# A change to a kernel

A Trainium2 kernel in raw Bass. Each change is traced through the code before it is run; then its result is given, and at the end why.

## The inputs

From the reference program:

~~~python
kernel_name = 'mk_adj_preln_d1_adj_r2_5d7581'
_drawn_inputs = setup_inputs
def setup_inputs(seed: int=0):
    np.random.seed(seed)
    _w = jnp.asarray
    def _rec_inputs():
        import jax
        import jax.numpy as jnp
        _gk = jax.random.key(seed)
        x = 7.22e-05 + 1 * jax.random.normal(jax.random.fold_in(_gk, 1), (64, 128, 512), jnp.float32)
        _a = jax.random.bernoulli(jax.random.fold_in(_gk, 2), 0.03125, (128, 128))
        _a = jnp.logical_or(_a, jnp.swapaxes(_a, -1, -2))
        _a = jnp.logical_or(_a, jnp.eye(128, dtype=bool))
        _af = _a.astype(jnp.float32)
        _af = _af * jax.random.uniform(jax.random.fold_in(_gk, 3), (128, 128), jnp.float32, 0.05, 0.108252)
        adj = _af
        return (x, adj)
    x, adj = _rec_inputs()
    def _L0_gnn_setup():
        import jax, jax.numpy as jnp
        import numpy as np
        def _ada_gcn(xn, weight, bias):
            N, B, L = xn.shape
            x_norm = xn / jnp.maximum(jnp.linalg.norm(xn, axis=-1, keepdims=True), 1e-12)
            mean_sim = jnp.einsum('nbl,mbl->nm', x_norm, x_norm) / B
            k = max(int(N * 0.3), 1)
            _, idx = jax.lax.top_k(mean_sim, k + 1)
            rows = jnp.arange(N)[:, None]
            non_self = idx != rows
            order = jnp.cumsum(non_self.astype(jnp.int32), axis=1) - 1
            keep = non_self & (order < k)
            mask = jnp.zeros((N, N), dtype=bool).at[jnp.broadcast_to(rows, idx.shape), idx].set(keep)
            A = jnp.where(mask, mean_sim, jnp.zeros((), mean_sim.dtype))
            deg = A.sum(axis=0)
            dinv = jnp.where(deg > 0, jax.lax.rsqrt(deg), jnp.zeros((), deg.dtype))
            An = dinv[:, None] * A * dinv[None, :]
            xw = jnp.einsum('nbl,lo->nbo', xn, weight)
            out = jnp.einsum('sd,sbl->dbl', An, xw) + bias
            return out
        key = jax.random.key(seed)
        k1, k2 = jax.random.split(key)
        B, L, N = (32, 128, 512)
        x = jax.random.normal(k1, (B, L, N), dtype=jnp.float32)
        limit = float(np.sqrt(6.0 / (L + L)))
        weight = jax.random.uniform(k2, (L, L), dtype=jnp.float32, minval=-limit, maxval=limit)
        bias = jnp.zeros((L,), dtype=jnp.float32)
        return {'x': x, 'weight': weight, 'bias': bias}
    _L0_gnn_all = _L0_gnn_setup()
    _L0_gnn_in = {k: v for k, v in _L0_gnn_all.items() if k in ('bias',)}
    del _L0_gnn_all
    return {'x': x, 'adj': adj, 'L0_gnn_bias': _L0_gnn_in['bias']}
def setup_inputs(seed=0):
    import zlib
    import numpy as np
    out = dict(_drawn_inputs(seed))
    spreads = {'L0_gnn_bias': (0.0, 0.1)}
    factors = {}
    for name, (base, spread) in spreads.items():
        noise = np.random.default_rng([zlib.crc32(name.encode()), seed]).standard_normal(out[name].shape)
        drawn = base * np.exp(spread * noise) if base else spread * noise
        out[name] = jnp.asarray(drawn.astype(out[name].dtype))
    for name, factor in factors.items():
        out[name] = (out[name] * factor).astype(out[name].dtype)
    return out
~~~

## The kernel

This version passes the check below. Parts that the changes do not touch are left out, as marked.

~~~python
import math
import concourse.bass as bass
from concourse import mybir
from contextlib import ExitStack
def normal_quantile(share):
    low, high = -8.0, 8.0
    for _ in range(60):
        z = (low + high) / 2
        if (1.0 + math.erf(z / math.sqrt(2.0))) / 2 < share:
            low = z
        else:
            high = z
    return (low + high) / 2
def adaptive_gcn_block(nc: bass.Bass, x: bass.AP, adj: bass.AP, bias: bass.AP, out: bass.AP):
    f32, f16, bf16, i32 = mybir.dt.float32, mybir.dt.float16, mybir.dt.bfloat16, mybir.dt.int32
    ALU = mybir.AluOpType
    ACT = mybir.ActivationFunctionType
    AX_X = mybir.AxisListType.X
    B, L, N = x.shape
    P = 128
    NC = N // P
    G = 2
    NS = 4
    NG = B // G
    LEAD = 3
    NQ = G * NC + G
    TOP = max(int(N * 0.3), 1)
    EPS = 1e-5
    XN_SCALE = 2.0 ** 14
    SIM_SCALE = 1.0 / (XN_SCALE * XN_SCALE * B)
    W_SCALE = 2.0 ** 13
    XW_SCALE = 2.0 ** 3
    NORM_SCALE = XW_SCALE / (XN_SCALE * W_SCALE)
    DINV_SCALE = 2.0 ** 6
    TOP_BIT = 29
    PICK = 16
    GOAL = TOP - PICK // 2
    QUANTILE = normal_quantile(1.0 - GOAL / (N - 1))
    DENSITY = N * math.exp(-QUANTILE * QUANTILE / 2) / math.sqrt(2 * math.pi)
    GAINS = (0.9, 0.8, 0.7)
    SEGS = 4
    EARLY = 20
    EARLY_FLAG, EARLY_KEPT, EARLY_DEG, EARLY_ROW = 15, 14, 17, 18
    MIX_BANKS = 4
    x_v = x.rearrange("(g j) l n -> g l j n", j=G)
    out_v = out.rearrange("(g j) l n -> g l j n", j=G)
    ctx = ExitStack()
    with ctx:
        def sb(name, shape, dt=f32):
            return ctx.enter_context(nc.sbuf_tensor(name, shape, dt))
        def pb(name):
            return ctx.enter_context(nc.psum_tensor(name, [P, N], f32))
        def sem(name):
            return ctx.enter_context(nc.semaphore(name))
        parts = sb("parts", [P, B, 2, N], f16)
        x_ring = sb("x_ring", [P, NS, G, N])
        h_ring = sb("h_ring", [P, NS, G, N])
        squares = sb("squares", [P, 4, N])
        squares_lo = sb("squares_lo", [P, 4, N], f16)
        wide = sb("wide", [P, 4, N])
        sim = sb("sim", [P, NC, N])
        an_hi = sb("an_hi", [P, NC, N], f16)
        an_lo = sb("an_lo", [P, NC, N], f16)
        ident = sb("ident", [P, P])
        ones = sb("ones", [P, 1])
        ones_hi = sb("ones_hi", [P, 1], bf16)
        ones_lo = sb("ones_lo", [P, 1], f16)
# ... lines 68 to 91 left out
        piece_largest = sb("piece_largest", [P, NC, SEGS, 8])
        piece_least = sb("piece_least", [P, NC])
        missed = sb("missed", [P, NC])
        largest = sb("largest", [P, NC, PICK])
        one_hot = sb("one_hot", [P, NC, PICK - 1])
        picked = sb("picked", [P, 2, NC, PICK - 1])
        value = sb("value", [P, 2, NC])
        unsure = sb("unsure", [P, NC + 1])
        unsure_rows = sb("unsure_rows", [1, 1], i32)
# ... lines 101 to 107 left out
        adjacency = h_ring[:, 0:2].rearrange("p s g n -> p (s g) n")
# ... lines 109 to 115 left out
        an_scale = sb("an_scale", [P, 1])
# ... lines 117 to 119 left out
        small = pb("small")
# ... lines 121 to 140 left out
        lo_ready = sem("lo_ready")
        dve_step = sem("dve_step")
        norm_scaled = sem("norm_scaled")
        gram_done = sem("gram_done")
        w_max_ready = sem("w_max_ready")
        w_row_ready = sem("w_row_ready")
        w_split_ready = sem("w_split_ready")
        act_evac = sem("act_evac")
        dve_evac = sem("dve_evac")
        turned = sem("turned")
        sim_full = sem("sim_full")
        sim_ready = sem("sim_ready")
        row_std_ready = sem("row_std_ready")
        unsure_ready = sem("unsure_ready")
        unsure_summed = sem("unsure_summed")
        redo_step = sem("redo_step")
        kept_first = sem("kept_first")
        kept_split = sem("kept_split")
        kept = sem("kept")
        row_means = sem("row_means")
        deg_summed = sem("deg_summed")
        deg_taken = sem("deg_taken")
        deg_root_ready = sem("deg_root_ready")
        dinv_ready = sem("dinv_ready")
        dinv_row_ready = sem("dinv_row_ready")
        an_wide = sem("an_wide")
        an_hi_ready = sem("an_hi_ready")
        an_ready = sem("an_ready")
        scale_ready = sem("scale_ready")
        xw_ready = sem("xw_ready")
        xw_wide = sem("xw_wide")
        xw_hi = sem("xw_hi")
        xw_lo = sem("xw_lo")
        x_again = [sem(f"x_again{i}") for i in range(NS)]
        mixed = sem("mixed")
        scaled = sem("scaled")
        added = sem("added")
        stored = [sem(f"stored{i}") for i in range(NS)]
        def upper_half(t, k):
            return t[:, k].bitcast(bf16).rearrange("p (n h) -> p n h", h=2)[:, :, 1]
        block = ctx.enter_context(nc.Block())
        @block.sync
        def _(sp):
            def load(g, slot):
                sp.dma_start(x_ring[:, slot], x_v[g]).then_inc(x_loaded[slot], 16)
            load(0, 0)
            sp.dma_start(w[:], adj).then_inc(s_w_in, 16)
            sp.dma_start(bias_t[:], bias.rearrange("(l a) -> l a", a=1)).then_inc(s_w_in, 16)
            for slot in range(1, NS):
                load(slot, slot)
            with sp.Fori(1, NG // NS) as p:
                for slot in range(NS):
                    g = p * NS + slot
                    sp.wait_ge(h_ready, (g - NS + 1) * G)
                    load(g, slot)
            def load_again(g, slot):
                sp.dma_start(x_ring[:, slot], x_v[g]).then_inc(x_again[slot], 16)
# ... lines 198 to 200 left out
            def store(g, slot):
                sp.wait_ge(added, (g + 1) * G)
                sp.dma_start(out_v[g], h_ring[:, slot]).then_inc(stored[slot], 16)
# ... lines 204 to 212 left out
        def _(pool):
# ... lines 214 to 217 left out
            nc.gpsimd.iota(order[:], pattern=[[1, PICK]], base=1, channel_multiplier=0,
                           allow_small_or_imprecise_dtypes=True)
            def first_half(q, i):
                if 0 <= i - 1 < NG:
# ... lines 222 to 233 left out
                if LEAD <= i - 1 < NG + LEAD:
                    pool.wait_ge(inv_ready, q)
                    nc.gpsimd.tensor_tensor(
                        node_norm[:, bass.ds((q - 1 - LEAD) * G, G), :].rearrange("p b c -> p (b c)"),
                        power[:, (i - 1) % 4, 0:G * NC], inv[:, (i - 1) % NS, 0:G * NC],
                        ALU.mult).then_inc(norm_kept, 1)
            for q in range(1, 5):
                first_half(q, q)
# ... lines 242 to 254 left out
            def xw_lo_part(b, k):
                pool.wait_ge(xw_hi, b + 1)
                nc.gpsimd.tensor_tensor(parts[:, b, 1, :], wide[:, k], parts[:, b, 0, :],
                                        ALU.subtract).then_inc(xw_lo, 1)
            def add_x(b, i):
                u, j = (i // G) % NS, i % G
                if j == 0:
                    pool.wait_ge(x_again[u], (b - u * G) * 2 + 16)
                pool.wait_ge(scaled, b + 1)
                y = h_ring[:, u, j, :]
                nc.gpsimd.tensor_tensor(y, y, x_ring[:, u, j, :], ALU.add).then_inc(added, 1)
            for b in range(EARLY):
                if b == EARLY_KEPT:
                    for i in range(2):
                        pool.wait_ge(kept_first, i + 1)
                        nc.gpsimd.tensor_tensor(adjacency_lo[:, i], adjacency[:, i], upper_half(adjacency, i),
                                                ALU.subtract).then_inc(kept_split, 1)
# ... lines 272 to 281 left out
        def _(act):
            act.wait_ge(s_memset, 1)
            def first_half(q, i):
                def relu(j):
                    b, u = (q - 1) * G + j, (i - 1) % NS
                    if j == 0:
                        act.wait_ge(ln_ready, q)
                    if i - 1 >= NS:
                        act.wait_ge(wide_ready, b + 1 - NS * G)
                    nc.scalar.activation(h_ring[:, u, j], x_ring[:, u, j], ACT.Relu, bias=shift[:, u, j:j + 1],
                                         scale=inv[:, u, G * NC + j:G * NC + j + 1]).then_inc(h_ready, 1)
                def square(j):
                    b, u = (q - 1) * G + j, (i - 1) % NS
                    act.wait_ge(h_ready, b + 1)
                    if i - 1 >= 2:
                        act.wait_ge(summed, b - 3)
                    nc.scalar.activation(squares[:, (u * G + j) % 4], h_ring[:, u, j],
                                         ACT.Square).then_inc(square_ready, 1)
                def hi_part(j):
                    b = (q - 4) * G + j
                    act.wait_ge(wide_ready, b + 1)
                    nc.scalar.activation(parts[:, b, 0, :], wide[:, ((i - 4) * G + j) % 4],
                                         ACT.Copy).then_inc(hi_ready, 1)
                new, old = 0 <= i - 1 < NG, 0 <= i - 4 < NG
                if new:
                    relu(0)
                if i < NG + LEAD:
                    act.wait_ge(power_ready, q + 1)
                    nc.scalar.activation(root[:, i % 2], power[:, i % 4], ACT.Sqrt).then_inc(root_ready, 1)
                if new:
# ... lines 312 to 316 left out
                    square(1)
                if old:
                    hi_part(1)
            for q in range(5):
                first_half(q, q)
            with act.Fori(5, 33, 4) as q:
                for i in range(5, 9):
                    first_half(q + (i - 5), i)
            for q in range(33, NG + 4):
                first_half(q, q)
            act.wait_ge(gram_done, 1)
            nc.scalar.activation(squares[:, 3], cross[:], ACT.Copy,
                                 scale=SIM_SCALE).then_inc(act_evac, 1)
            nc.scalar.activation(sim[:, 0, P:N], gram[0][:, P:N], ACT.Copy, scale=SIM_SCALE).then_inc(act_evac, 1)
            act.wait_ge(row_means, 1)
            nc.scalar.activation(row_std[:], row_mean[:, :, 1], ACT.Sqrt).then_inc(row_std_ready, 1)
            act.wait_ge(norm_scaled, 1)
            def early_scale(b):
                act.wait_ge(xw_ready, b + 1)
                if b >= 4:
                    act.wait_ge(xw_lo, b - 3)
                for c in range(NC):
                    last = nc.scalar.activation(wide[:, b % 4, c * P:(c + 1) * P], bank[b % 2][:, c * P:(c + 1) * P],
                                                ACT.Copy, scale=node_norm[:, b, c:c + 1])
                last.then_inc(xw_wide, 1)
            def xw_hi_part(b, k):
                act.wait_ge(xw_wide, b + 1)
                nc.scalar.activation(parts[:, b, 0, :], wide[:, k], ACT.Copy).then_inc(xw_hi, 1)
            early_scale(0)
            for b in range(1, EARLY):
                if b == EARLY_DEG:
                    act.wait_ge(deg_taken, 1)
                    nc.scalar.activation(deg_root[:], deg[:], ACT.Sqrt).then_inc(deg_root_ready, 1)
                early_scale(b)
                xw_hi_part(b - 1, (b - 1) % 4)
            xw_hi_part(EARLY - 1, (EARLY - 1) % 4)
            act.wait_ge(scale_ready, 1)
            for c in range(NC):
                act.wait_ge(an_wide, c + 1)
                nc.scalar.activation(an_hi[:, c], sim[:, c], ACT.Copy, scale=an_scale[:]).then_inc(an_hi_ready, 1)
            def scale_and_bias(b, i):
                u, j = (i // G) % NS, i % G
                if i >= NS * G and j == 0:
                    act.wait_ge(stored[u], (b - u * G) * 2)
                act.wait_ge(mixed, b + 1)
                nc.scalar.activation(h_ring[:, u, j], gram[i % MIX_BANKS][:], ACT.Identity,
                                     bias=bias_t[:], scale=out_scale[:]).then_inc(scaled, 1)
            def second_half(b, i):
                if i + EARLY < B:
                    xw_hi_part(b + EARLY, (i + EARLY) % 4)
                scale_and_bias(b, i)
            for b in range(8):
                second_half(b, b)
            with act.Fori(1, 5) as p:
                for i in range(8, 16):
                    second_half(p * 8 + (i - 8), i)
            for b in range(40, B):
                second_half(b, b)
        @block.vector
        def _(dve):
            def rsqrt_newton(v, approx_root, t, result, sems, count):
                def first():
                    nc.vector.reciprocal(t[:, 0], approx_root).then_inc(sems[0], 1)
                def second():
                    dve.wait_ge(sems[0], count)
                    nc.vector.scalar_tensor_tensor(out=t[:, 1], in0=v, scalar=-0.5, in1=t[:, 0],
                                                   op0=ALU.mult, op1=ALU.mult).then_inc(sems[1], 1)
                def third():
                    dve.wait_ge(sems[1], count)
                    nc.vector.tensor_tensor(t[:, 2], t[:, 1], t[:, 0], ALU.mult).then_inc(sems[2], 1)
                def fourth():
                    dve.wait_ge(sems[2], count)
                    return nc.vector.scalar_tensor_tensor(out=result, in0=t[:, 2], scalar=1.5, in1=t[:, 0],
                                                          op0=ALU.add, op1=ALU.mult)
                return first, second, third, fourth
            def bn_stats(q, i, j):
                if j == 0:
                    dve.wait_ge(x_loaded[i % NS], load_count(q, i))
                return nc.vector.bn_stats(stats[:, i % 2, j], x_ring[:, i % NS, j])
            def load_count(q, i):
                return (q - i % NS) * (16 // NS) + 16
            def first_half(q, i):
# ... lines 399 to 401 left out
                def unit_vectors(j):
                    b, u = (q - 4) * G + j, (i - 4) % NS
                    dve.wait_ge(bcast_ready, b + 1)
                    if i - 4 >= 2:
                        dve.wait_ge(lo_ready, b - 3)
                    nc.vector.scalar_tensor_tensor(out=wide[:, (u * G + j) % 4], in0=h_ring[:, u, j], scalar=XN_SCALE,
                                                   in1=bank[j][:], op0=ALU.mult, op1=ALU.mult).then_inc(wide_ready, 1)
                live = i < NG + LEAD
                if 0 <= i - 2 < NG:
# ... lines 411 to 450 left out
                if i < NG:
                    nc.vector.scalar_tensor_tensor(out=shift[:, i % NS], in0=mean_var[:, i % 4, :, 0], scalar=-1.0,
                                                   in1=inv[:, i % NS, var_cols], op0=ALU.mult,
                                                   op1=ALU.mult).then_inc(ln_ready, 1)
                if i + 1 < NG:
                    for j in range(G):
# ... lines 457 to 462 left out
            nc.vector.tensor_reduce(w_t[:, 0:1], w[:], axis=AX_X, op=ALU.max,
                                    apply_absolute_value=True).then_inc(w_max_ready, 1)
            dve.wait_ge(w_row_ready, 1)
            nc.vector.reduce_max(w_t[:, 1:2], bank[1][:, 0:P], AX_X).then_inc(dve_step, 1)
            dve.wait_ge(dve_step, 1)
            nc.vector.tensor_scalar_max(w_t[:, 2:3], w_t[:, 1:2], 2.0 ** -100).then_inc(dve_step, 1)
            dve.wait_ge(dve_step, 2)
            nc.vector.tensor_single_scalar(w_top[:].bitcast(i32), w_t[:, 2:3].bitcast(i32), 0x7F800000,
                                           ALU.bitwise_and).then_inc(dve_step, 1)
            dve.wait_ge(dve_step, 3)
            nc.vector.reciprocal(w_t[:, 3:4], w_top[:]).then_inc(dve_step, 1)
            dve.wait_ge(dve_step, 4)
            nc.vector.tensor_scalar(w[:], w[:], w_t[:, 3:4], W_SCALE, ALU.mult, ALU.mult).then_inc(dve_step, 1)
            dve.wait_ge(dve_step, 5)
            nc.vector.tensor_copy(w_hi[:], w[:]).then_inc(dve_step, 1)
            dve.wait_ge(dve_step, 6)
            nc.vector.tensor_tensor(w_lo[:], w[:], w_hi[:], ALU.subtract).then_inc(w_split_ready, 1)
            at = 6
# ... lines 481 to 492 left out
            for q in range(30, NG + 4):
                first_half(q, q)
            def step(ins):
                nonlocal at
                at += 1
                ins.then_inc(dve_step, 1)
                dve.wait_ge(dve_step, at)
            dve.wait_ge(gram_done, 1)
            for i in range(1, NC - 1):
# ... lines 502 to 517 left out
            nc.vector.tensor_copy(sim[:, 1, 0:P], bank[1][:, 0:P])
            nc.vector.tensor_copy(sim[:, 2, 0:2 * P], bank[1][:, P:3 * P]).then_inc(sim_full, 1)
            dve.wait_ge(sim_full, 1)
            sample = ((P, N), (2 * P, N), (0, 2 * P), (0, 3 * P))
            for i in range(NC):
                last = nc.vector.bn_stats(row_stats[:, i], sim[:, i, sample[i][0]:sample[i][1]])
            step(last)
            for i in range(NC):
                last = nc.vector.bn_aggr(row_mean[:, i], row_stats[:, i])
# ... lines 527 to 529 left out
            nc.vector.tensor_scalar_mul(per_count[:], row_std[:], 1.0 / DENSITY)
            step(nc.vector.scalar_tensor_tensor(out=theta[:], in0=row_std[:], scalar=QUANTILE, in1=row_mean[:, :, 0],
                                                op0=ALU.mult, op1=ALU.add))
            def count_reaching(to, thresholds):
                for i in range(NC):
                    last = nc.vector.tensor_scalar(an_hi[:, i], sim[:, i], thresholds[:, i:i + 1], None,
                                                   ALU.is_ge, ALU.add, accum_out=to[:, i:i + 1])
                return last
            for gain in GAINS:
                step(count_reaching(count, theta))
                step(nc.vector.scalar_tensor_tensor(out=move[:], in0=count[:], scalar=-float(GOAL), in1=per_count[:],
                                                    op0=ALU.add, op1=ALU.mult))
                step(nc.vector.scalar_tensor_tensor(out=theta[:], in0=move[:], scalar=gain, in1=theta[:],
                                                    op0=ALU.mult, op1=ALU.add))
            count_reaching(count, theta)
            for i in range(NC):
                last = nc.vector.scalar_tensor_tensor(out=under[:, i], in0=sim[:, i], scalar=theta[:, i:i + 1],
                                                      in1=sim[:, i], op0=ALU.is_lt, op1=ALU.mult)
            step(last)
            for i in range(NC):
                for k in range(SEGS):
                    last = nc.vector.max(piece_largest[:, i, k], under[:, i, k * (N // SEGS):(k + 1) * (N // SEGS)])
            step(last)
            pieces = piece_largest[:].rearrange("p c k e -> p c (k e)")
            nc.vector.tensor_reduce(piece_least[:], piece_largest[:, :, :, 7], axis=AX_X, op=ALU.max)
            for i in range(NC):
                last = nc.vector.max(largest[:, i, 0:8], pieces[:, i])
            step(last)
            for i in range(NC):
                last = nc.vector.match_replace(pieces[:, i], largest[:, i, 0:8], pieces[:, i], -2.0)
            step(last)
            nc.vector.tensor_scalar(rank_wanted[:], count[:], -1.0, float(TOP), ALU.mult, ALU.add)
            for i in range(NC):
                last = nc.vector.max(largest[:, i, 8:16], pieces[:, i])
            step(last)
            step(nc.vector.tensor_tensor(one_hot[:], order[:, 0:PICK - 1].unsqueeze(1).to_broadcast([P, NC, PICK - 1]),
                                         rank_wanted[:].unsqueeze(2).to_broadcast([P, NC, PICK - 1]), ALU.is_equal))
            nc.vector.tensor_tensor(picked[:, 0], one_hot[:], largest[:, :, 0:PICK - 1], ALU.mult)
            step(nc.vector.tensor_tensor(picked[:, 1], one_hot[:], largest[:, :, 1:PICK], ALU.mult))
            step(nc.vector.reduce_sum(value[:].rearrange("p a c -> p (a c)"),
                                      picked[:].rearrange("p a c k -> p (a c) k"), AX_X))
            step(nc.vector.tensor_tensor(missed[:], piece_least[:], value[:, 1], ALU.max))
            step(nc.vector.tensor_tensor(unsure[:, 0:NC], missed[:], value[:, 0], ALU.is_ge))
            nc.vector.reduce_max(unsure[:, NC:NC + 1], unsure[:, 0:NC], AX_X).then_inc(unsure_ready, 1)
            for i in range(NC):
                last = nc.vector.scalar_tensor_tensor(out=adjacency[:, i], in0=sim[:, i], scalar=value[:, 0, i:i + 1],
                                                      in1=sim[:, i], op0=ALU.is_ge,
                                                      op1=ALU.mult).then_inc(kept_first, 1)
            def split_kept(i):
                return nc.vector.tensor_tensor(adjacency_lo[:, i], adjacency[:, i], upper_half(adjacency, i),
                                               ALU.subtract)
            for i in (2, 3):
                dve.wait_ge(kept_first, i + 1)
                last = split_kept(i)
            step(last)
            dve.wait_ge(kept_split, 2)
            dve.wait_ge(unsure_summed, 1)
            step(nc.vector.tensor_copy(unsure_rows[:], small[0:1, 0:1]))
            redo = [0]
            def redo_wait(ins):
                redo[0] += 1
                ins.then_inc(redo_step, 1)
                dve.wait_ge(redo_step, redo[0])
            again = dve.value_load(unsure_rows[0:1, 0:1], min_val=0, max_val=P)
            with dve.If(again > 0):
                nc.vector.memset(best[:], 0)
                redo_wait(nc.vector.memset(bit[:], 1 << TOP_BIT))
                SEARCH = 5
                with dve.Fori(0, TOP_BIT + 1) as it:
                    start = it * SEARCH + redo[0]
                    nc.vector.tensor_tensor(cand[:], best[:], bit[:], ALU.bitwise_or).then_inc(redo_step, 1)
                    dve.wait_ge(redo_step, start + 1)
                    count_reaching(count, cand[:].bitcast(f32)).then_inc(redo_step, 1)
                    dve.wait_ge(redo_step, start + 2)
                    nc.vector.scalar_tensor_tensor(out=keep_bit[:], in0=count[:], scalar=float(TOP), in1=bit[:],
                                                   op0=ALU.is_ge, op1=ALU.mult).then_inc(redo_step, 1)
                    dve.wait_ge(redo_step, start + 3)
                    nc.vector.tensor_tensor(best[:], best[:], keep_bit[:], ALU.bitwise_or).then_inc(redo_step, 1)
                    nc.vector.tensor_single_scalar(bit[:], bit[:], 1, ALU.logical_shift_right).then_inc(redo_step, 1)
                    dve.wait_ge(redo_step, start + 5)
                redo[0] += (TOP_BIT + 1) * SEARCH
                for i in range(NC):
                    best_f = best[:, i:i + 1].bitcast(f32)
                    nc.vector.tensor_scalar(above[:, 0], sim[:, i], best_f, None, ALU.is_gt, ALU.add,
                                            accum_out=count[:, i:i + 1])
                    redo_wait(nc.vector.tensor_scalar(equal[:, 0], sim[:, i], best_f, None, ALU.is_equal))
                    nc.vector.tensor_scalar(need[:, i:i + 1], count[:, i:i + 1], -1.0, float(TOP), ALU.mult, ALU.add)
                    redo_wait(nc.vector.tensor_tensor_scan(rank[:, 0], equal[:, 0], zeros[:], 0.0, ALU.add, ALU.add))
                    redo_wait(nc.vector.scalar_tensor_tensor(out=equal[:, 0], in0=rank[:, 0], scalar=need[:, i:i + 1],
                                                             in1=equal[:, 0], op0=ALU.is_le, op1=ALU.mult))
                    redo_wait(nc.vector.tensor_tensor(above[:, 0], above[:, 0], equal[:, 0], ALU.add))
                    redo_wait(nc.vector.tensor_tensor(adjacency[:, i], sim[:, i], above[:, 0], ALU.mult))
                    redo_wait(split_kept(i))
            nc.vector.engine_nop().then_inc(kept, 1)
            dve.wait_ge(deg_summed, 1)
            nc.vector.tensor_scalar_max(deg[:], small[:, 0:NC], 2.0 ** -100).then_inc(deg_taken, 1)
            dve.wait_ge(deg_root_ready, 1)
            newton = rsqrt_newton(deg[:], deg_root[:], deg_t, deg_t[:, 3], (newton_a, newton_b, newton_c), NG + LEAD + 1)
            for part in newton[:3]:
                part()
            step(newton[3]())
            nc.vector.scalar_tensor_tensor(out=dinv[:], in0=deg[:], scalar=2.0 ** -100, in1=deg_t[:, 3],
                                           op0=ALU.is_gt, op1=ALU.mult).then_inc(dinv_ready, 1)
            dve.wait_ge(dinv_row_ready, 1)
            step(nc.vector.reduce_max(d_top[:, 0:1], small[:], AX_X))
            def an(i):
                nc.vector.scalar_tensor_tensor(out=sim[:, i], in0=adjacency[:, i], scalar=dinv[:, i:i + 1],
                                               in1=small[:], op0=ALU.mult, op1=ALU.mult).then_inc(an_wide, 1)
            an(0)
            step(nc.vector.tensor_scalar_max(d_top[:, 1:2], d_top[:, 0:1], 2.0 ** -5))
            step(nc.vector.tensor_single_scalar(d_top[:, 2:3].bitcast(i32), d_top[:, 1:2].bitcast(i32), 0x7F800000,
                                                ALU.bitwise_and))
            step(nc.vector.reciprocal(d_top[:, 3:4], d_top[:, 2:3]))
            nc.vector.tensor_scalar(an_scale[:], d_top[:, 3:4], d_top[:, 3:4], DINV_SCALE * DINV_SCALE,
                                    ALU.mult, ALU.mult).then_inc(scale_ready, 1)
            an(1)
            step(nc.vector.tensor_scalar(out_scale[:], d_top[:, 2:3], d_top[:, 2:3], w_top[:], ALU.mult, ALU.mult))
            step(nc.vector.tensor_scalar_mul(out_scale[:], out_scale[:], 1.0 / (XW_SCALE * DINV_SCALE * DINV_SCALE)))
            for i in range(NC):
                if i + 2 < NC:
                    an(i + 2)
                dve.wait_ge(an_hi_ready, i + 1)
                nc.vector.scalar_tensor_tensor(out=an_lo[:, i], in0=sim[:, i], scalar=an_scale[:], in1=an_hi[:, i],
                                               op0=ALU.mult, op1=ALU.subtract).then_inc(an_ready, 1)
            def scale_by_norm(b, i):
                dve.wait_ge(xw_ready, b + 1)
                dve.wait_ge(xw_lo, b - 3)
                nc.vector.tensor_tensor(
                    wide[:, i % 4].rearrange("p (c l) -> p c l", c=NC), bank[i % 2][:].rearrange("p (c l) -> p c l", c=NC),
                    node_norm[:, b, :].unsqueeze(2).to_broadcast([P, NC, P]), ALU.mult).then_inc(xw_wide, 1)
            with dve.Fori(EARLY // 4, B // 4) as p:
                for i in range(4):
                    scale_by_norm(p * 4 + i, i)
        @block.tensor
        def _(pe):
            pe.wait_ge(s_memset, 1)
            for t in gram + [cross]:
                nc.tensor.matmul(t[:], zeros[:, 0:P], zeros[:], start=True, stop=False, skip_group_check=True)
            pe.wait_ge(s_const, 2)
            pe.wait_ge(w_max_ready, 1)
            nc.tensor.matmul(bank[1][:, 0:P], w_t[:, 0:1].to_broadcast([P, P]), ident[:], is_transpose=True,
                             start=True, stop=True).then_inc(w_row_ready, 1)
            def first_half(q, i):
                def broadcast(j):
                    b, r = (q - 4) * G + j, (i - 1) % NS
                    if j == 0:
                        pe.wait_ge(inv_ready, q)
                    if i - 4 >= 1:
                        pe.wait_ge(wide_ready, b - 1)
                    elif j == 1:
                        pe.wait_ge(w_split_ready, 1)
                    for c in range(NC):
                        k = j * NC + c
# ... lines 683 to 685 left out
                def sum_squares(j):
                    b, k = (q - 2) * G + j, ((i - 2) * G + j) % 4
                    if j == 0 and i - 2 >= 1:
                        pe.wait_ge(power_ready, q - 2 + LEAD)
                    pe.wait_ge(square_split[j], q - 1)
                    upper = upper_half(squares, k)
                    for c in range(NC):
                        at = small[:, j * NC + c:j * NC + c + 1]
                        nodes = slice(c * P, (c + 1) * P)
                        nc.tensor.matmul(at, upper[:, nodes], ones_hi[:], start=True, stop=False)
                        last = nc.tensor.matmul(at, squares_lo[:, k, nodes], ones_lo[:], start=False, stop=True)
                    last.then_inc(summed, 1)
                for j in range(G):
# ... lines 699 to 705 left out
            def gram_step(b, final):
                pe.wait_ge(lo_ready, b + 1)
                for i in range(NC):
                    own = slice(i * P, (i + 1) * P)
                    hi_i, lo_i = parts[:, b, 0, own], parts[:, b, 1, own]
                    nc.tensor.matmul(gram[i][:, i * P:N], hi_i, parts[:, b, 0, i * P:N],
                                     start=False, stop=final and i == NC - 1, skip_group_check=True)
                    last = nc.tensor.matmul(cross[:, own], hi_i, lo_i, start=False, stop=final, skip_group_check=True)
                    if i < NC - 1:
                        right = slice((i + 1) * P, N)
                        nc.tensor.matmul(gram[i][:, right], hi_i, parts[:, b, 1, right],
                                         start=False, stop=False, skip_group_check=True)
                        nc.tensor.matmul(gram[i][:, right], lo_i, parts[:, b, 0, right],
                                         start=False, stop=final, skip_group_check=True)
                if final:
                    last.then_inc(gram_done, 1)
            for q in range(2, 5):
                first_half(q, q)
            with pe.Fori(5, 33, 4) as q:
                for i in range(5, 9):
                    first_half(q + (i - 5), i)
            for q in range(33, NG + 5):
                first_half(q, q)
            pe.wait_ge(act_evac, 1)
            for i in range(NC):
                last = nc.tensor.transpose(small[:, i * P:(i + 1) * P], diag_half[:, i], ident[:])
            last.then_inc(turned, 1)
            pe.wait_ge(act_evac, 2)
            pe.wait_ge(dve_evac, 1)
            for k, (i, j) in enumerate(((0, 3), (1, 3), (2, 3))):
                nc.tensor.transpose(bank[0][:, k * P:(k + 1) * P], sim[:, i, j * P:(j + 1) * P], ident[:])
            for k, (i, j) in enumerate(((0, 1), (0, 2), (1, 2))):
                last = nc.tensor.transpose(bank[1][:, k * P:(k + 1) * P], sim[:, i, j * P:(j + 1) * P], ident[:])
            last.then_inc(turned, 1)
            pe.wait_ge(w_split_ready, 1)
            pe.wait_ge(sim_full, 1)
            def project(b, i):
                if i >= 2:
                    pe.wait_ge(xw_wide, b - 1)
                for c in range(NC):
                    to = bank[i % 2][:, c * P:(c + 1) * P]
                    nodes = slice(c * P, (c + 1) * P)
                    nc.tensor.matmul(to, parts[:, b, 0, nodes], w_hi[:], start=True, stop=False)
                    nc.tensor.matmul(to, parts[:, b, 0, nodes], w_lo[:], start=False, stop=False)
                    last = nc.tensor.matmul(to, parts[:, b, 1, nodes], w_hi[:], start=False, stop=True)
                last.then_inc(xw_ready, 1)
            for b in range(EARLY_FLAG):
                project(b, b)
            pe.wait_ge(unsure_ready, 1)
            nc.tensor.matmul(small[0:1, 0:1], unsure[:, NC:NC + 1], ones[:], start=True,
                             stop=True).then_inc(unsure_summed, 1)
            for b in range(EARLY_FLAG, EARLY_DEG):
                project(b, b)
            pe.wait_ge(kept, 1)
            for d in range(NC):
                for c in range(NC):
                    nodes = slice(d * P, (d + 1) * P)
                    nc.tensor.matmul(small[:, d:d + 1], upper_half(adjacency, c)[:, nodes], ones_hi[:],
                                     start=c == 0, stop=False)
                    last = nc.tensor.matmul(small[:, d:d + 1], adjacency_lo[:, c, nodes], ones_lo[:],
                                            start=False, stop=c == NC - 1)
            last.then_inc(deg_summed, 1)
            for b in range(EARLY_DEG, EARLY_ROW):
                project(b, b)
            pe.wait_ge(dinv_ready, 1)
            for c in range(NC):
                last = nc.tensor.matmul(small[:, c * P:(c + 1) * P], dinv[:, c:c + 1].to_broadcast([P, P]), ident[:],
                                        is_transpose=True, start=True, stop=True)
            last.then_inc(dinv_row_ready, 1)
            for b in range(EARLY_ROW, EARLY):
                project(b, b)
            def mix(b, i):
                to = gram[i % MIX_BANKS]
                if i >= MIX_BANKS:
                    pe.wait_ge(scaled, b + 1 - MIX_BANKS)
                pe.wait_ge(xw_lo, b + 1)
                for c in range(NC):
                    if i == 0:
                        pe.wait_ge(an_ready, c + 1)
                    cols = slice(c * P, (c + 1) * P)
                    nc.tensor.matmul(to[:], parts[:, b, 0, cols], an_hi[:, c], start=c == 0, stop=False)
                    nc.tensor.matmul(to[:], parts[:, b, 0, cols], an_lo[:, c], start=False, stop=False)
                    last = nc.tensor.matmul(to[:], parts[:, b, 1, cols], an_hi[:, c], start=False, stop=c == NC - 1)
                last.then_inc(mixed, 1)
            def second_half(b, i):
                if i + EARLY < B:
                    project(b + EARLY, i + EARLY)
                mix(b, i)
            for b in range(4):
                second_half(b, b)
            with pe.Fori(1, (B - EARLY) // 4) as p:
                for i in range(4, 8):
                    second_half(p * 4 + (i - 4), i)
            with pe.Fori((B - EARLY) // 4, B // 4) as p:
                for i in range(B - EARLY, B - EARLY + 4):
                    mix(p * 4 + (i - (B - EARLY)), i)
_INS = ['x', 'adj', 'L0_gnn_bias']
_OUTS = [((64, 128, 512), 'float32')]
def kernel(**inputs):
    import numpy as _np
    import concourse.bacc as _bacc
    from concourse import mybir as _mybir
    from concourse.bass_utils import run_bass_kernel_spmd as _run
    nc = _bacc.Bacc("TRN2", target_bir_lowering=False, num_devices=1)
    arrays, args = {}, []
    for name in _INS:
        a = _np.ascontiguousarray(inputs[name])
        arrays[f"in_{name}_dram"] = a
        args.append(nc.dram_tensor(f"in_{name}_dram", a.shape, _mybir.dt.from_np(a.dtype), kind="ExternalInput").ap())
    for i, (shape, dtype) in enumerate(_OUTS):
        dt = _mybir.dt.from_np(_np.dtype(dtype))
        args.append(nc.dram_tensor(f"out_{i}_dram", shape, dt, kind="ExternalOutput").ap())
# ... lines 818 to 821 left out
~~~

## The check

Each version is built for the chip and then run in the instruction-level simulator with its race detector on. The run must end, and the outputs must be finite and agree with the reference within bounds. A version can fail by a data race, a semaphore race, a deadlock, NaN or inf, wrong values, a read of memory that it has not written, or a refusal by the build. The simulator fills memory that was never written with NaN and refuses most reads of bytes that still belong to an earlier tile.

## Change 1, to the kernel above

~~~diff
--- before.py
+++ after.py
@@ -40,7 +40,8 @@
     GAINS = (0.9, 0.8, 0.7)
     SEGS = 4
     EARLY = 20
-    EARLY_FLAG, EARLY_KEPT, EARLY_DEG, EARLY_ROW = 15, 14, 17, 18
+    EARLY_FLAG, EARLY_KEPT, EARLY_DEG, EARLY_ROW = 15, 14, 17, 17
+    EARLY_AN = 18
     MIX_BANKS = 4
     x_v = x.rearrange("(g j) l n -> g l j n", j=G)
     out_v = out.rearrange("(g j) l n -> g l j n", j=G)
@@ -168,6 +169,7 @@
         an_ready = sem("an_ready")
         scale_ready = sem("scale_ready")
         xw_ready = sem("xw_ready")
+        early_wide = sem("early_wide")
         xw_wide = sem("xw_wide")
         xw_hi = sem("xw_hi")
         xw_lo = sem("xw_lo")
@@ -338,22 +340,27 @@
                 for c in range(NC):
                     last = nc.scalar.activation(wide[:, b % 4, c * P:(c + 1) * P], bank[b % 2][:, c * P:(c + 1) * P],
                                                 ACT.Copy, scale=node_norm[:, b, c:c + 1])
-                last.then_inc(xw_wide, 1)
-            def xw_hi_part(b, k):
-                act.wait_ge(xw_wide, b + 1)
+                last.then_inc(early_wide, 1)
+            def xw_hi_part(b, k, early=False):
+                if early:
+                    act.wait_ge(early_wide, b + 1)
+                else:
+                    act.wait_ge(xw_wide, b + 1 - EARLY)
                 nc.scalar.activation(parts[:, b, 0, :], wide[:, k], ACT.Copy).then_inc(xw_hi, 1)
             early_scale(0)
             for b in range(1, EARLY):
                 if b == EARLY_DEG:
                     act.wait_ge(deg_taken, 1)
                     nc.scalar.activation(deg_root[:], deg[:], ACT.Sqrt).then_inc(deg_root_ready, 1)
+                if b == EARLY_AN:
+                    act.wait_ge(scale_ready, 1)
+                    for c in range(NC):
+                        act.wait_ge(an_wide, c + 1)
+                        nc.scalar.activation(an_hi[:, c], sim[:, c], ACT.Copy,
+                                             scale=an_scale[:]).then_inc(an_hi_ready, 1)
                 early_scale(b)
-                xw_hi_part(b - 1, (b - 1) % 4)
-            xw_hi_part(EARLY - 1, (EARLY - 1) % 4)
-            act.wait_ge(scale_ready, 1)
-            for c in range(NC):
-                act.wait_ge(an_wide, c + 1)
-                nc.scalar.activation(an_hi[:, c], sim[:, c], ACT.Copy, scale=an_scale[:]).then_inc(an_hi_ready, 1)
+                xw_hi_part(b - 1, (b - 1) % 4, early=True)
+            xw_hi_part(EARLY - 1, (EARLY - 1) % 4, early=True)
             def scale_and_bias(b, i):
                 u, j = (i // G) % NS, i % G
                 if i >= NS * G and j == 0:
@@ -568,29 +575,37 @@
             step(nc.vector.tensor_tensor(picked[:, 1], one_hot[:], largest[:, :, 1:PICK], ALU.mult))
             step(nc.vector.reduce_sum(value[:].rearrange("p a c -> p (a c)"),
                                       picked[:].rearrange("p a c k -> p (a c) k"), AX_X))
-            step(nc.vector.tensor_tensor(missed[:], piece_least[:], value[:, 1], ALU.max))
-            step(nc.vector.tensor_tensor(unsure[:, 0:NC], missed[:], value[:, 0], ALU.is_ge))
+            def keep(i):
+                nc.vector.scalar_tensor_tensor(out=adjacency[:, i], in0=sim[:, i], scalar=value[:, 0, i:i + 1],
+                                               in1=sim[:, i], op0=ALU.is_ge, op1=ALU.mult).then_inc(kept_first, 1)
+            nc.vector.tensor_tensor(missed[:], piece_least[:], value[:, 1], ALU.max).then_inc(dve_step, 1)
+            keep(0)
+            dve.wait_ge(dve_step, at + 1)
+            nc.vector.tensor_tensor(unsure[:, 0:NC], missed[:], value[:, 0], ALU.is_ge).then_inc(dve_step, 1)
+            keep(1)
+            dve.wait_ge(dve_step, at + 2)
             nc.vector.reduce_max(unsure[:, NC:NC + 1], unsure[:, 0:NC], AX_X).then_inc(unsure_ready, 1)
-            for i in range(NC):
-                last = nc.vector.scalar_tensor_tensor(out=adjacency[:, i], in0=sim[:, i], scalar=value[:, 0, i:i + 1],
-                                                      in1=sim[:, i], op0=ALU.is_ge,
-                                                      op1=ALU.mult).then_inc(kept_first, 1)
+            at += 2
+            for i in range(2, NC):
+                keep(i)
             def split_kept(i):
                 return nc.vector.tensor_tensor(adjacency_lo[:, i], adjacency[:, i], upper_half(adjacency, i),
                                                ALU.subtract)
+            dve.wait_ge(unsure_summed, 1)
+            step(nc.vector.tensor_copy(unsure_rows[:], small[0:1, 0:1]))
             for i in (2, 3):
                 dve.wait_ge(kept_first, i + 1)
                 last = split_kept(i)
-            step(last)
+            last.then_inc(dve_step, 1)
+            at += 1
+            again = dve.value_load(unsure_rows[0:1, 0:1], min_val=0, max_val=P)
+            dve.wait_ge(dve_step, at)
             dve.wait_ge(kept_split, 2)
-            dve.wait_ge(unsure_summed, 1)
-            step(nc.vector.tensor_copy(unsure_rows[:], small[0:1, 0:1]))
             redo = [0]
             def redo_wait(ins):
                 redo[0] += 1
                 ins.then_inc(redo_step, 1)
                 dve.wait_ge(redo_step, redo[0])
-            again = dve.value_load(unsure_rows[0:1, 0:1], min_val=0, max_val=P)
             with dve.If(again > 0):
                 nc.vector.memset(best[:], 0)
                 redo_wait(nc.vector.memset(bit[:], 1 << TOP_BIT))
@@ -740,8 +755,10 @@
             pe.wait_ge(w_split_ready, 1)
             pe.wait_ge(sim_full, 1)
             def project(b, i):
-                if i >= 2:
-                    pe.wait_ge(xw_wide, b - 1)
+                if 2 <= i < EARLY + 2:
+                    pe.wait_ge(early_wide, b - 1)
+                elif i >= 2:
+                    pe.wait_ge(xw_wide, b - 1 - EARLY)
                 for c in range(NC):
                     to = bank[i % 2][:, c * P:(c + 1) * P]
                     nodes = slice(c * P, (c + 1) * P)
@@ -788,9 +805,9 @@
                     last = nc.tensor.matmul(to[:], parts[:, b, 1, cols], an_hi[:, c], start=False, stop=c == NC - 1)
                 last.then_inc(mixed, 1)
             def second_half(b, i):
+                mix(b, i)
                 if i + EARLY < B:
                     project(b + EARLY, i + EARLY)
-                mix(b, i)
             for b in range(4):
                 second_half(b, b)
             with pe.Fori(1, (B - EARLY) // 4) as p:
~~~

### Trace

1. Hunks in order.
 - Constants: `EARLY_ROW` 18 to 17, new `EARLY_AN = 18`.
 - New semaphore `early_wide`.
 - ACT: `early_scale` increments `early_wide`; `xw_hi_part` gets an `early` switch; the four `an_hi` activations move into the early loop at b = 18. Buffers: `wide`, `bank`, `parts`, `sim`, `an_hi`.
 - DVE: `keep(0)`, `keep(1)` go between the `missed`/`unsure` operations; manual counts on `dve_step`; the copy of `small[0:1, 0:1]` moves before the splits; `value_load` moves before the waits for the splits.
 - PE `project`: waits on `early_wide` or `xw_wide` by i.
 - PE `second_half`: `mix` before `project`.

2. `early_wide` and `xw_wide` counts. ACT adds one to `early_wide` for each b = 0..19. DVE `scale_by_norm` runs `Fori(EARLY // 4, B // 4)`, p = 5..15, b = 20..63, adding one to `xw_wide` each, so batch b gives count b - 19. Non-early `xw_hi_part` waits `xw_wide >= b + 1 - EARLY`: b = 20 waits 1, b = 40 waits 21, b = 63 waits 44. Each is exactly its batch. Early: `xw_hi_part(b - 1, ..., early=True)` waits b, the count of batch b - 1. The last, b = 19, waits 20. Each semaphore now has one incrementing engine, so no wait can be met by a mixture.

3. Does `project` protect `bank[i % 2]` from overwrite? It needs batch b - 2 read out. b = 2: `early_wide >= 1`. b = 19: 18 (batch 17). In `second_half(0)`, `project(20, 20)` takes the first branch and waits 19, batch 18, bank 0. `project(21, 21)` waits 20, batch 19, bank 1. `project(22, 22)` waits `xw_wide >= 1`, batch 20 by DVE. In the loop i + EARLY is 24..27, always the second branch; b = 43 projects 63 and waits 42, batch 61. The switch point 22 is right for both banks.

4. `wide` slots. DVE writes slot 0 for b = 20 after `dve.wait_ge(xw_lo, b - 3)` = 17, the pool's read of batch 16. That pool operation waited `xw_hi >= 17`, so the ACT read is finished too. b = 23 waits 20, batch 19. ACT's own early writes wait `xw_lo >= b - 3` from b = 4. Nothing in the split weakens this. DVE may now reach batch 20 before ACT's batch 19 only if `xw_ready >= 21`, after `project(20)`; those use slots 0 and 3 and banks 0 and 1, which are disjoint.

5. Does `EARLY_ROW = 17` with `EARLY_AN` form a cycle? PE: projects 0..14, unsure matmul, projects 15 and 16, `wait kept`, degrees, empty range(17, 17), `wait dinv_ready`, transposes, projects 17..19. ACT at b = 17 waits `deg_taken` before `early_scale(17)`, having finished `early_scale(16)` (`xw_ready >= 17`, met by project 16). DVE emits `deg_taken` after `deg_summed`, gets `deg_root_ready`, makes `dinv_ready`. So `project(17)` needs only `early_wide >= 16` besides. ACT then does `early_scale(17)` and `xw_hi_part(16)`, and reaches b = 18 waiting `scale_ready`. DVE needs `dinv_row_ready`, which PE sets before project 17. DVE then runs `an(0)`, `scale_ready`, `an(1)`; in its loop i = 0 issues `an(2)` and waits `an_hi_ready >= 1`, which ACT can give from `an_wide >= 1`; i = 1 issues `an(3)` and waits 2. ACT's c = 3 needs `an_wide >= 4`, issued after `an_hi_ready` 1. No circle. Meanwhile project 18 waits 17 and project 19 waits 18, both met by ACT before b = 18 blocks.

6. Pool in this stretch. At b = 14 it waits `kept_first` 1 and 2. ACT at 17 needs `xw_lo >= 14`, batches 0..13, before the pool's pause; at 18 it needs 15, after the pool's split, which depends only on DVE's `keep`. DVE waits `unsure_summed`, needing project 14, hence `early_wide >= 13`, hence `xw_lo >= 9`. All are upstream of the pause.

7. `small` under the new order. DVE copies `small[0:1, 0:1]` after `unsure_summed`; `step` waits for it. PE's degree matmuls wait `kept`, issued later on DVE. The degrees are read before `dinv_ready`; the transposes come after. Afterwards PE writes only `bank` and `gram`, while DVE's `an(i)` reads `small`. No bank is shared between two engines at once.

8. The DVE counts. Let `at` = A after `step(reduce_sum)`. `missed` brings A + 1; `keep(0)` needs only `value`, already waited. Wait A + 1, `unsure` brings A + 2, wait A + 2, then `reduce_max` reads `unsure`, and `at += 2`. `at` belongs to this same function (`at = 6`), so the plain assignment is legal, and `step` sees it by `nonlocal`. The copy's `step` gives A + 3. The last split gives A + 4, with `at += 1` and `wait_ge(dve_step, at)` after the load. Later steps continue from there.

9. Does `value_load` read `unsure_rows` too soon? `step(nc.vector.tensor_copy(unsure_rows[:], ...))` waited for its completion before the splits. The splits write only `adjacency_lo`. The branch rewrites `adjacency` and its low parts only after both `dve.wait_ge(dve_step, at)` and `kept_split >= 2`. Closed by those two lines, still ahead of `dve.If`.

10. `keep(0)` earlier: it overwrites `adjacency`, which is `h_ring` slots 0 and 1. The alias of `under` is left out (lines 101 to 115). If it overlapped, the last reads of `under` are the `nc.vector.max` calls, followed by `step(last)`, still before `keep(0)`. `missed`, `unsure`, `value` and `piece_least` are separate tensors. Each split waits `kept_first` i + 1; the pool's too. The Trainium skill calls VectorE a strict FIFO but says a same-engine read-after-write still needs a semaphore; these waits supply it.

11. `mix` before `project`. `mix(0)` waits `xw_lo >= 1` and `an_ready` 1..4, so both `an_hi` and `an_lo` are written. It overwrites `gram[0]`, whose first-half reads ended before `sim_full`, which PE awaited before any projection. For b >= 4 it waits `scaled >= b - 3`; `scaled` for b - 4 follows ACT's `xw_hi_part(b + 16)`, which needs project b + 16, issued by PE in its trip b - 4. At b = 4 that is project 20, already queued ahead. At b = 43 it is project 59, trip 39. The final loop, b = 44..63, has no projection left. The order holds without a cycle.

12. ACT's second half: `xw_hi_part(20)` before `scale_and_bias(0)` needs `scale_by_norm(20)`, which needs project 20, behind `mix(0)`. `mix(0)` has no `scaled` wait since i < 4. Pool's later order (lines 272 to 281) is left out, but `add_x(b)` needs `scaled` b + 1, and `scale_by_norm(b + 20)` needs only `xw_lo >= b + 17`, of an earlier trip.

13. `h_ring` reuse: `scale_and_bias(0)` overwrites `adjacency` after `mixed >= 1`, which follows `an_ready` 4, after all four `an(i)` reads. `out_scale` is finished by `step` before the first `an_lo`. The new `an_hi` position reads `an_scale` after `scale_ready`. DVE's old count writes into `an_hi` precede `scale_ready`.

14. Forecast. No fault follows from the printed lines. The riskiest new access is PE's write of `bank` at the handover, batches 20 to 22; `if 2 <= i < EARLY + 2:` with `b - 1`, and the `elif` with `b - 1 - EARLY`, close it. The remaining risk lies in the left-out pool and sync lines. The version should pass.

Verdict before the run: it passes the check (chance of passing: 90 in 100).

### Result

The version passed the check.

## Why change 1 passed

A near version failed with a semaphore race:

~~~text
SemaphoreRace: DVE (I-2226) increments semaphore 155:xw_wide from 20 to 21 and is not ordered after Activation (I-1222)'s wait for it >= 20, which can be met by Activation (I-1218) (incremented it to 20) and also by this update: on hardware the wait may pass after either.
~~~

From that version to this one:

~~~diff
--- before.py
+++ after.py
@@ -170,4 +170,5 @@
         scale_ready = sem("scale_ready")
         xw_ready = sem("xw_ready")
+        early_wide = sem("early_wide")
         xw_wide = sem("xw_wide")
         xw_hi = sem("xw_hi")
@@ -340,7 +341,10 @@
                     last = nc.scalar.activation(wide[:, b % 4, c * P:(c + 1) * P], bank[b % 2][:, c * P:(c + 1) * P],
                                                 ACT.Copy, scale=node_norm[:, b, c:c + 1])
-                last.then_inc(xw_wide, 1)
-            def xw_hi_part(b, k):
-                act.wait_ge(xw_wide, b + 1)
+                last.then_inc(early_wide, 1)
+            def xw_hi_part(b, k, early=False):
+                if early:
+                    act.wait_ge(early_wide, b + 1)
+                else:
+                    act.wait_ge(xw_wide, b + 1 - EARLY)
                 nc.scalar.activation(parts[:, b, 0, :], wide[:, k], ACT.Copy).then_inc(xw_hi, 1)
             early_scale(0)
@@ -356,6 +360,6 @@
                                              scale=an_scale[:]).then_inc(an_hi_ready, 1)
                 early_scale(b)
-                xw_hi_part(b - 1, (b - 1) % 4)
-            xw_hi_part(EARLY - 1, (EARLY - 1) % 4)
+                xw_hi_part(b - 1, (b - 1) % 4, early=True)
+            xw_hi_part(EARLY - 1, (EARLY - 1) % 4, early=True)
             def scale_and_bias(b, i):
                 u, j = (i // G) % NS, i % G
@@ -752,6 +756,8 @@
             pe.wait_ge(sim_full, 1)
             def project(b, i):
-                if i >= 2:
-                    pe.wait_ge(xw_wide, b - 1)
+                if 2 <= i < EARLY + 2:
+                    pe.wait_ge(early_wide, b - 1)
+                elif i >= 2:
+                    pe.wait_ge(xw_wide, b - 1 - EARLY)
                 for c in range(NC):
                     to = bank[i % 2][:, c * P:(c + 1) * P]
~~~

The easiest place to break is the handover of the `xw_wide` count from ACT (batches 0 to 19) to DVE (20 to 63).

In the starting kernel both engines incremented it. ACT issued `xw_hi_part(EARLY - 1, ...)`, which waits for 20, before the four `an_hi` activations. DVE waits for all four through `dve.wait_ge(an_hi_ready, i + 1)` before `scale_by_norm`, so its first increment came after ACT's wait.

Moving those activations to `if b == EARLY_AN:` (18) removes that order: `an_hi_ready` can reach 4 before batch 19 is scaled. DVE's batch 20 otherwise needs `xw_ready` 21 and `xw_lo` 17, and neither needs ACT's wait for 20 or the increment to 20 that this wait counts.

The near version kept the shared count. Its message supplies the rule: ACT's wait for 20 could be met by ACT's I-1218 or DVE's I-2226. The wait I-1222 is likely `xw_hi_part(19)`. This version gives ACT `last.then_inc(early_wide, 1)` and leaves `xw_wide` to DVE. The early waits use `early_wide`, the later ones `act.wait_ge(xw_wide, b + 1 - EARLY)`. PE switches at `if 2 <= i < EARLY + 2:`, where project 21 waits `early_wide` 20 and project 22 waits `xw_wide` 1. Behaviour on the chip: not run.

The trace in hindsight. The forecast was right. Step 2 decided it: one incrementing engine per semaphore, with offsets that recount correctly. Steps 3 and 4 support it, and step 4 sees that DVE's batch 20 may precede ACT's batch 19, but no step says that moving `an_hi` removed the old order.

Step 12 is false in "needs only `xw_lo >= b+17`": `scale_by_norm(b + 20)` also waits `xw_ready` for b + 21.

Steps 6 and 12 rest partly on left-out pool lines, and step 11's order before `sim_full` partly on left-out evacuation lines. The pass settles those doubts for the simulator only.

To carry over. When work is moved earlier on one engine, check whether its semaphore was also what ordered another engine's increments after a wait on a count that both engines raise, or after the increments which that wait counts; separate counts with the right offset remove that dependence.
